# A change to a kernel

A Trainium2 kernel in raw Bass. Each change is traced through the code before it is run; then its result is given, and at the end why.

## The inputs

From the reference program:

~~~python
kernel_name = 'mk_adaln_d1_jaxref_r8_4765b1'
~~~

The reference program's inputs, by name, type and shape:

~~~text
L0_attn_hidden_states: float32 [8, 256, 256]
L0_attn_Wq: float32 [256, 32, 64]
L0_attn_bq: float32 [32, 64]
L0_attn_Wk: float32 [256, 8, 64]
L0_attn_bk: float32 [8, 64]
L0_attn_Wv: float32 [256, 8, 64]
L0_attn_bv: float32 [8, 64]
L0_attn_Wo: float32 [32, 64, 256]
L0_attn_bo: float32 [256]
L0_attn_sinks: float32 [32]
L0_ffn_gate_w: float32 [256, 64]
L0_ffn_bias: float32 [64]
L0_ffn_w_gate: float32 [64, 256, 96]
L0_ffn_w_up: float32 [64, 256, 96]
L0_ffn_w_down: float32 [64, 96, 256]
L0_ffn_ws_gate: float32 [256, 96]
L0_ffn_ws_up: float32 [256, 96]
L0_ffn_ws_down: float32 [96, 256]
L0_c: float32 [8, 256]
L0_wmod: float32 [256, 1536]
~~~

## The kernel

This version passes the check below. Parts that the changes do not touch are left out, as marked.

~~~python
from contextlib import ExitStack
import numpy as np
import concourse.bass as bass
from concourse import mybir
F32, F32R, BF16, U32, I32 = (mybir.dt.float32, mybir.dt.float32r, mybir.dt.bfloat16,
                             mybir.dt.uint32, mybir.dt.int32)
ALU = mybir.AluOpType
ACT = mybir.ActivationFunctionType
AX = mybir.AxisListType
P = 128
B, S, M = 8, 256, 256
H, HKV, D = 32, 8, 64
R = H // HKV
NT = S // P
# ... lines 15 to 21 left out
E, K, F = 64, 6, 96
G, KG = 8, 4
CAP = 2 * (2 * 128 * K // E)
# ... lines 25 to 90 left out
def build(nc, t):
# ... lines 92 to 94 left out
    with ExitStack() as ctx:
# ... lines 96 to 100 left out
        slot_weight = sb("slot_weight", [P, B * NT, K])
# ... lines 102 to 105 left out
        with ExitStack() as c:
            def sa(name, shape, dt=F32):
                return sb(name, shape, dt, c)
            k = dict(
                x=x, ident=ident, slot_index=slot_index, slot_weight=slot_weight,
# ... lines 111 to 128 left out
        experts(nc, t, w, x, ident, slot_index, slot_weight, xbuf, ybuf, mod_dram)
# ... lines 130 to 136 left out
def setup(nc, t, k, late, zero, xbuf, mod_dram):
    with ExitStack() as c:
        def sb(name, shape, dt=F32):
            return c.enter_context(nc.sbuf_tensor(name, shape, dt))
        def sem(name):
            return c.enter_context(nc.semaphore(name))
# ... lines 143 to 160 left out
        small_in, x_in, mod_in = (sem(n) for n in ("small_in", "x_in", "mod_in"))
        w_in = [sem(f"w_in{g}") for g in range(HKV)]
        const_in, zeroed = sem("const_in"), sem("zeroed")
        cond_exp, cond_step, cond_turned, cond_copied = (sem(n) for n in ("cond_exp", "cond_step", "cond_turned", "cond_copied"))
        mod_done, mod_step, mod_out, hi_done, lo_done = (sem(n) for n in ("mod_done", "mod_step", "mod_out", "hi_done", "lo_done"))
        stat_step, std_done, eps_set, neg_done, idr_done = (sem(n) for n in ("stat_step", "std_done", "eps_set", "neg_done", "idr_done"))
# ... lines 167 to 218 left out
        def _(dve):
            link_count = [0]
            def link(ins):
                link_count[0] += 1
                ins.then_inc(cond_step, 1)
# ... lines 224 to 228 left out
            link(nc.vector.tensor_tensor(cond_s[:], cond_e[:], cond[:], ALU.mult))
# ... lines 230 to 244 left out
            nc.vector.tensor_scalar(sign[:], gates, 0.0, 2.0, ALU.is_ge, ALU.mult).then_inc(mod_step, 1)
            nc.vector.scalar_tensor_tensor(size[:], gates, -1.0, gates, ALU.mult, ALU.max).then_inc(mod_step, 1)
# ... lines 247 to 250 left out
            nc.vector.tensor_tensor(gates, size[:], sign[:], ALU.mult).then_inc(mod_step, 2)
# ... lines 252 to 255 left out
            link(nc.vector.tensor_tensor(nwt[:], rstd[:], rstd[:], ALU.mult))
            link(nc.vector.tensor_scalar_add(std[:], mv[:, :, 1], EPS))
            link(nc.vector.tensor_tensor(nwt[:], nwt[:], std[:], ALU.mult))
            link(nc.vector.tensor_scalar(nwt[:], nwt[:], -0.5, 1.5, ALU.mult, ALU.add))
            link(nc.vector.tensor_tensor(rstd[:], rstd[:], nwt[:], ALU.mult))
            link(nc.vector.scalar_tensor_tensor(nmr[:], mv[:, :, 0], -1.0, rstd[:], ALU.mult, ALU.mult))
# ... lines 262 to 285 left out
def attention(nc, t, k, w, late, xbuf, mod_dram):
    x, ident = k["x"], k["ident"]
    tickets = Tickets()
    with ExitStack() as c:
# ... lines 290 to 293 left out
        def sem(name):
            return c.enter_context(nc.semaphore(name))
# ... lines 296 to 349 left out
        match = sb("match", [P, K, E])
        kmiss = sb("kmiss", [P, NT, 8])
        scatter_index = sb("scatter_index", [P, NT, 8], U32)
        has_slot = sb("has_slot", [P, NT, K], BF16)
        any_slot = sb("any_slot", [1, NT, K])
# ... lines 355 to 361 left out
        mod_a_in, mod_b_in, gate_a_in = sem("mod_a_in"), sem("mod_b_in"), sem("gate_a_in")
        preset, h_scaled, h_mult, h_ready, ht_hi_done, ht_ready = (
            sem(n) for n in ("preset", "h_scaled", "h_mult", "h_ready", "ht_hi_done", "ht_ready"))
        proj_done, proj_read, v_read, sin_done, cos_done, roped, qk_hi_done, qk_lo_done, key_again_done = (
            sem(n) for n in ("proj_done", "proj_read", "v_read", "sin_done", "cos_done", "roped", "qk_hi_done", "qk_lo_done", "key_again_done"))
        filled = [sem(f"filled{i}") for i in range(2)]
        drained = [sem(f"drained{i}") for i in range(2)]
        scores_done, row_max_done, neg_max_done, sink_arg_done, probs_done, sink_exp_done = (
            sem(n) for n in ("scores_done", "row_max_done", "neg_max_done", "sink_arg_done", "probs_done", "sink_exp_done"))
        pv_done, denom_done, heads_done, op_done = (sem(n) for n in ("pv_done", "denom_done", "heads_done", "op_done"))
        attn_read, attn_gated, x1_done, norm_step, seed_done, h2_scaled, h2_mult, h2_done = (
            sem(n) for n in ("attn_read", "attn_gated", "x1_done", "norm_step", "seed_done", "h2_scaled", "h2_mult", "h2_done"))
        sg_exp, rs_copied, sg_step, hs_step, shared_gated, x_done = (
            sem(n) for n in ("sg_exp", "rs_copied", "sg_step", "hs_step", "shared_gated", "x_done"))
        route_step, sel_done, pos_copied, scattered, index_done = (
            sem(n) for n in ("route_step", "sel_done", "pos_copied", "scattered", "index_done"))
        slots_flagged, scatters_counted = sem("slots_flagged"), sem("scatters_counted")
# ... lines 379 to 407 left out
        def norm2_modulate(eng, b):
            eng.wait_ge(h2_scaled, 2 * b + 2)
            eng.wait_ge(mod_b_in, 16 * (b + 1))
            eng.tensor_tensor(h2[:], h2[:], mod_b[:, 1:2].to_broadcast((P, NT, M)), ALU.mult).then_inc(h2_mult, 1)
            eng.wait_ge(h2_mult, b + 1)
            eng.tensor_tensor(h2[:], h2[:], mod_b[:, 0:1].to_broadcast((P, NT, M)), ALU.add).then_inc(h2_done, 1)
        @block.sync
        def _(sp):
            def load_a(b):
                sp.dma_start(mod_a[:], mod_dram[bass.ds(b, 1), 0:2].to_broadcast((P, 2, M))).then_inc(mod_a_in, 16)
            def load_gate(b):
                sp.dma_start(gate_a[:], mod_dram[bass.ds(b, 1), 2:3].to_broadcast((P, 1, M))).then_inc(gate_a_in, 16)
            def load_b(b):
                sp.dma_start(mod_b[:], mod_dram[bass.ds(b, 1), 3:6].to_broadcast((P, 3, M))).then_inc(mod_b_in, 16)
# ... lines 422 to 442 left out
        def _(pool):
            def norm_modulate(b):
# ... lines 445 to 449 left out
                nc.gpsimd.tensor_tensor(h_norm[:], h_norm[:], mod_a[:, 1:2].to_broadcast((P, NT, M)), ALU.mult)\
                    .then_inc(h_mult, 1)
                pool.wait_ge(h_mult, b + 1)
                nc.gpsimd.tensor_tensor(h_norm[:], h_norm[:], mod_a[:, 0:1].to_broadcast((P, NT, M)), ALU.add)\
                    .then_inc(h_ready, 2)
            def rope_cos(n, i):
# ... lines 456 to 458 left out
                nc.gpsimd.tensor_tensor(rope_a[:, i].rearrange("p (h d) -> p h d", d=D),
                                        qk_raw[:, i].rearrange("p (h d) -> p h d", d=D),
                                        k["cos"][:, i:i + 1].to_broadcast((P, R + 1, D)), ALU.mult).then_inc(cos_done, 1)
            def rope_add(n, i):
                pool.wait_ge(cos_done, 2 * n + i + 1)
                pool.wait_ge(sin_done, 2 * n + i + 1)
                nc.gpsimd.tensor_tensor(rope_a[:, i], rope_a[:, i], rope_b[:, i], ALU.add).then_inc(roped, 1)
# ... lines 466 to 470 left out
            def residual(b):
                pool.wait_ge(attn_read, b + 1)
                pool.wait_ge(gate_a_in, 16 * (b + 1))
                nc.gpsimd.tensor_tensor(attn[:], attn[:], gate_a[:].to_broadcast((P, NT, M)), ALU.mult)\
                    .then_inc(attn_gated, 1)
                wait_apart(pool, attn_gated, b + 1)
                xb = x[:, bass.ds(b * NT, NT)]
                nc.gpsimd.tensor_tensor(xb, xb, attn[:], ALU.add).then_inc(x1_done, 1)
            def shared_act(b):
                pool.wait_ge(sg_step, 3 * b + 3)
                pool.wait_ge(rs_copied, b + 1)
                nc.gpsimd.tensor_tensor(hs[:], sg[:, :, E:], rs[:, :, E:E + F], ALU.mult).then_inc(hs_step, 1)
                pool.wait_ge(hs_step, 2 * b + 1)
                nc.gpsimd.tensor_tensor(hs[:], hs[:], rs[:, :, E + F:], ALU.mult).then_inc(hs_step, 1)
            def add_shared(b):
                wait_apart(pool, shared_gated, b + 1)
                xb = x[:, bass.ds(b * NT, NT)]
                nc.gpsimd.tensor_tensor(xb, xb, shared[:], ALU.add).then_inc(x_done, 1)
            def scatter_rows(i, j):
                nc.gpsimd.indirect_dma_start(
                    xbuf, bass.IndirectOffsetOnAxis(ap=scatter_index[:, i, j:j + 1], axis=0),
# ... lines 492 to 498 left out
            pairs = [(i, j) for i in range(NT) for j in range(K)]
# ... lines 500 to 533 left out
            def end():
                shared_act(B - 1)
                pool.wait_ge(scatters_counted, 3)
                counts = [pool.value_load(n_scatters[0:1, i:i + 1], min_val=0, max_val=K) for i in range(NT)]
                for i, j in pairs:
                    with pool.If(counts[i] > j):
                        scatter_rows(i, j)
                add_shared(B - 1)
                pool.wait_ge(scattered, 16 * (NT * K * (B - 1) + counts[0] + counts[1]))
            rounds(pool, step, start, end)
        @block.scalar
        def _(act):
# ... lines 546 to 548 left out
            def norm_scale(b):
                if not isinstance(b, int) or b > 0:
                    act.wait_ge(ht_ready, b)
                for i in range(NT):
                    nc.scalar.activation(h_norm[:, i], x[:, bass.ds(b * NT + i, 1)], ACT.Identity,
                                         bias=k["nmr"][:, bass.ds(b * NT + i, 1)],
                                         scale=k["rstd"][:, bass.ds(b * NT + i, 1)]).then_inc(h_scaled, 1)
# ... lines 556 to 569 left out
            def positions_out(section, b, fb):
# ... lines 571 to 576 left out
                act.sem_inc(drained[bank], 1)
# ... lines 578 to 585 left out
            def norm2_scale(b):
                act.wait_ge(norm_step, NORM_STEPS * (b + 1))
                if not isinstance(b, int) or b > 0:
                    act.wait_ge(scattered, 16 * NT * K * b)
                for i in range(NT):
                    nc.scalar.activation(h2[:, i], x[:, bass.ds(b * NT + i, 1)], ACT.Identity,
# ... lines 592 to 656 left out
        def _(dve):
# ... lines 658 to 660 left out
            def ht_low(section, name, b, nb):
# ... lines 662 to 666 left out
                dve.sem_inc(drained[bank], 1)
            def add_bias(n, g, quad, i):
# ... lines 669 to 671 left out
                nc.vector.tensor_tensor(qk_raw[:, i], pj[:, 0:RW], k["bias"][:, g, 0:RW], ALU.add)\
                    .then_inc(proj_read, 1)
                nc.vector.tensor_tensor(v[:, quad, i, 0:D], pj[:, RW:GW], k["bias"][:, g, RW:GW], ALU.add)\
                    .then_inc(v_read, 1)
            def rope_sin(n, i):
# ... lines 677 to 682 left out
                nc.vector.tensor_tensor(b2, q2, sn, ALU.mult).then_inc(sin_done, 1)
# ... lines 684 to 687 left out
            def negate_maxima(n, g, par, i):
                dve.wait_ge(row_max_done, 2 * (2 * n + i) + 2)
                nc.vector.scalar_tensor_tensor(neg_max[:, par, i], row_max[:, par, i], -1.0,
                                               k["neg_sink"][:, g], ALU.mult, ALU.min).then_inc(neg_max_done, 1)
            def sink_exponents(n, g, par):
                dve.wait_ge(neg_max_done, 2 * n + 2)
                nc.vector.tensor_tensor(sink_arg[:, par], neg_max[:, par],
                                        k["sink"][:, g:g + 1].to_broadcast((P, NT, R)), ALU.add)\
                    .then_inc(sink_arg_done, 1)
            def normalise(n, par, i):
# ... lines 698 to 701 left out
                nc.vector.tensor_tensor(d, full[:, :, D:D + 1], sink_exp[:, par, i].unsqueeze(2), ALU.add)\
# ... lines 703 to 706 left out
                nc.vector.tensor_tensor(heads[:, par, i].rearrange("p (h d) -> p h d", d=D), full[:, :, 0:D],
                                        d.to_broadcast((P, R, D)), ALU.mult).then_inc(heads_done, 1)
            def attention_out(b):
# ... lines 710 to 714 left out
                nc.vector.tensor_tensor(attn[:], op[:], k["bo"][:].unsqueeze(1).to_broadcast((P, NT, M)), ALU.add)\
                    .then_inc(attn_read, 1)
            class Chain:
                def __init__(self, semaphore, total):
                    self.semaphore, self.total, self.done = semaphore, total, 0
                def __call__(self, fb, *instructions):
                    for ins in instructions:
                        ins.then_inc(self.semaphore, 1)
# ... lines 723 to 728 left out
            def norm2_stats(b):
# ... lines 730 to 732 left out
                norm(b, *[nc.vector.bn_stats(st2[:, i], x[:, bass.ds(b * NT + i, 1)]) for i in two])
                norm(b, *[nc.vector.bn_aggr(mv2[:, i], st2[:, i]) for i in two])
            def norm2_guess(b):
# ... lines 736 to 738 left out
                norm(b, nc.vector.tensor_scalar(y2[:].bitcast(I32), z2[:].bitcast(I32), -1.0, float(SEED),
                                                ALU.mult, ALU.add))
            def norm2_newton(b):
                norm(b, nc.vector.tensor_tensor(z2[:], y2[:], y2[:], ALU.mult))
                norm(b, nc.vector.scalar_tensor_tensor(z2[:], z2[:], -0.5, var2[:], ALU.mult, ALU.mult))
                norm(b, nc.vector.scalar_tensor_tensor(y2[:], z2[:], 1.5, y2[:], ALU.add, ALU.mult))
            def norm2_shift(b):
                norm(b, nc.vector.scalar_tensor_tensor(nmr2[:], mv2[:, :, 0], -1.0, y2[:], ALU.mult, ALU.mult))
# ... lines 747 to 754 left out
            def release_rs(section, b, fb):
                bank, _, _ = tickets.use(section, "RS", b)
                dve.wait_ge(rs_copied, fb + 1)
                dve.sem_inc(drained[bank], 1)
# ... lines 759 to 761 left out
            def route_bests(fb):
                pick(fb, nc.vector.tensor_tensor(sbias[:], sg[:, :, 0:E], k["r_bias"][:].unsqueeze(1).to_broadcast((P, NT, E)), ALU.add))
                pick(fb, *[nc.vector.max(top2[:, i, g], sbias[:, i, g * 8:g * 8 + 8]) for i in two for g in range(G)])
            def route_groups(fb):
                pick(fb, nc.vector.tensor_tensor(gscore[:, :, 0:G], top2[:, :, :, 0], top2[:, :, :, 1], ALU.add))
# ... lines 767 to 769 left out
            def route_candidates(fb):
                pick(fb, nc.vector.tensor_tensor(gmask[:], grep[:, :, 0:G], gscore[:, :, 0:G], ALU.not_equal))
                pick(fb, nc.vector.tensor_scalar(gneg[:], gmask[:], -1.0, BIG, ALU.add, ALU.mult),
                     nc.vector.tensor_tensor(each(cand), each(sbias), gmask[:].unsqueeze(3).to_broadcast(full), ALU.mult))
                pick(fb, nc.vector.tensor_tensor(each(cand), each(cand), gneg[:].unsqueeze(3).to_broadcast(full), ALU.add))
            def route_experts(fb):
                pick(fb, *[nc.vector.max(etop[:, i], cand[:, i]) for i in two])
                pick(fb, nc.vector.memset(etop[:, :, K:], -BIG))
                pick(fb, *[nc.vector.match_replace(erep[:, i], etop[:, i], cand[:, i], -2.0 * BIG) for i in two])
                pick(fb, nc.vector.tensor_tensor(erep[:], erep[:], cand[:], ALU.not_equal))
                pick(fb, nc.vector.tensor_tensor(each(sel), each(erep), gmask[:].unsqueeze(3).to_broadcast(full), ALU.mult))
                dve.sem_inc(sel_done, 1)
            def route_weights(fb):
                pick(fb, nc.vector.tensor_tensor(weight[:], sg[:, :, 0:E], sel[:], ALU.mult))
                pick(fb, nc.vector.tensor_reduce(wsum[:], weight[:], AX.X, ALU.add))
                pick(fb, nc.vector.reciprocal(wsum[:], wsum[:]))
                pick(fb, nc.vector.scalar_tensor_tensor(weight[:], weight[:], ROUTE_SCALE,
                                                        wsum[:].unsqueeze(2).to_broadcast((P, NT, E)), ALU.mult, ALU.mult))
            def route_slots(fb):
                dve.wait_ge(pos_copied, fb + 1)
                pick(fb, nc.vector.scalar_tensor_tensor(valid[:], pos[:], float(CAP), sel[:], ALU.is_lt, ALU.mult),
                     nc.vector.tensor_tensor(key[:], pos[:], k["slot_base"][:].unsqueeze(1).to_broadcast((P, NT, E)), ALU.add),
                     nc.vector.tensor_tensor(taken[:], taken[:], sel[:, 0], ALU.add))
                pick(fb, nc.vector.tensor_tensor(key[:], key[:], valid[:], ALU.mult),
                     nc.vector.tensor_tensor(weight[:], weight[:], valid[:], ALU.mult),
                     nc.vector.tensor_tensor(taken[:], taken[:], sel[:, 1], ALU.add))
                pick(fb, *[nc.vector.max(ktop[:, i], key[:, i]) for i in two])
            def route_index(fb):
                if not isinstance(fb, int) or fb > 0:
                    dve.wait_ge(scattered, 16 * NT * K * fb)
                pick(fb, nc.vector.tensor_scalar(kmiss[:], ktop[:], 0.0, 1.0e6, ALU.is_equal, ALU.mult))
                pick(fb, nc.vector.scalar_tensor_tensor(kmiss[:], ktop[:], -1.0, kmiss[:], ALU.add, ALU.add))
                pick(fb, nc.vector.tensor_copy(scatter_index[:], kmiss[:]),
                     nc.vector.tensor_copy(k["slot_index"][:, bass.ds(fb * NT, NT)], kmiss[:]))
                dve.sem_inc(index_done, 1)
            def count_scatters():
                nc.vector.tensor_scalar(has_slot[:], kmiss[:, :, 0:K], float(SLOTS), None, ALU.is_lt).then_inc(slots_flagged, 1)
                bank = await_full(dve, "end", "COUNT", 0)
                nc.vector.tensor_scalar(any_slot[:], tb[bank][0:1, 0:NT * K].rearrange("o (i k) -> o i k", i=NT), 0.0, None,
                                        ALU.is_gt).then_inc(scatters_counted, 1)
                dve.wait_ge(scatters_counted, 1)
                dve.sem_inc(drained[bank], 1)
                nc.vector.tensor_reduce(counts_f[:], any_slot[:], AX.X, ALU.add).then_inc(scatters_counted, 1)
                dve.wait_ge(scatters_counted, 2)
                nc.vector.tensor_copy(n_scatters[:], counts_f[:]).then_inc(scatters_counted, 1)
            def route_match(fb, i):
                wide = (P, K, E)
                pick(fb, nc.vector.tensor_tensor(match[:], key[:, i:i + 1].to_broadcast(wide),
                                                 ktop[:, i, 0:K].unsqueeze(2).to_broadcast(wide), ALU.is_equal))
                pick(fb, nc.vector.tensor_tensor(match[:], match[:], weight[:, i:i + 1].to_broadcast(wide), ALU.mult))
                pick(fb, nc.vector.tensor_reduce(k["slot_weight"][:, bass.ds(fb * NT + i, 1)], match[:].unsqueeze(1),
                                                 AX.X, ALU.add))
            def shared_out(section, b, fb):
# ... lines 823 to 825 left out
                nc.vector.tensor_tensor(shared[:], tb[bank][:, :].rearrange("p (i m) -> p i m", i=NT),
                                        mod_b[:, 2:3].to_broadcast((P, NT, M)), ALU.mult).then_inc(shared_gated, 1)
                dve.wait_ge(shared_gated, fb + 1)
                dve.sem_inc(drained[bank], 1)
# ... lines 830 to 931 left out
        def _(pe):
# ... lines 933 to 1126 left out
                pe.wait_ge(preset, 1)
                turn_norm("start", "H", 0, 0)
                for n in range(2):
                    for i in range(NT):
                        project(0, n, n, i)
                for i in range(NT):
                    turn_q("start", f"Q{i}", 0, 0, 0, i)
                turn_k("start", "KT", 0, 0, 0)
                for name in ("Q1", "KT"):
                    await_drained(pe, "start", name, 0)
            def end():
                turn_norm2("end", 0, B - 1)
                router("end", 0)
                turn_shared("end", 0, B - 1)
                shared_down("end", 0)
                positions("end", 0, B - 1)
                pe.wait_ge(slots_flagged, 1)
                bank = claim("end", "COUNT", 0)
                nc.tensor.matmul(tb[bank][0:1, 0:NT * K], k["ones_b"][:, 0:1], has_slot[:].rearrange("p i k -> p (i k)"),
                                 start=True, stop=True).then_inc(filled[bank], 1)
            rounds(pe, step, start, end)
NORM_STEPS = 2 * NT + 3 + 3 * 3 + 1
ROUTE_STEPS = (1 + NT * G) + (1 + NT + 1 + NT) + (1 + 2 + 1) + (NT + 1 + NT + 1 + 1) + 4 \
    + (3 + 3 + NT) + (1 + 1 + 2) + 3 * NT
CHUNK = 4
CS = CHUNK * CAP
RING = 4
NCHUNK = E // CHUNK
HALF = CS // 2
PAIR_ROWS = P // 2
def expert_weights(nc, ctx, base, end):
    w = dict(gate_up=[], down=[],
             gate_up_in=[ctx.enter_context(nc.semaphore(f"gate_up_in{i}")) for i in range(RING)],
             down_in=[ctx.enter_context(nc.semaphore(f"down_in{i}")) for i in range(RING)])
    at = base
    for r in range(RING):
        w["gate_up"].append(nc.alloc_sbuf_tensor_at(f"w_gate_up{r}", [P, 2, CHUNK, KM * F], F32, offset=at))
        at += 2 * CHUNK * KM * F * 4
        w["down"].append(nc.alloc_sbuf_tensor_at(f"w_down{r}", [F, CHUNK, M], F32, offset=at))
        at += CHUNK * M * 4
    assert at <= end
    return w
def load_gate_up(sp, t, w, a, r):
    e = bass.ds(a * CHUNK, CHUNK)
    for u, name in enumerate(("w_gate", "w_up")):
        sp.dma_start(w["gate_up"][r][:, u], t[name].rearrange("e (p k) f -> p e (k f)", k=KM)[:, e])\
            .then_inc(w["gate_up_in"][r], 16)
def load_down(sp, t, w, a, r):
    sp.dma_start(w["down"][r][:], t["w_down"].rearrange("e f m -> f e m")[:, bass.ds(a * CHUNK, CHUNK)])\
        .then_inc(w["down_in"][r], 16)
def experts(nc, t, w, x, ident, slot_index, slot_weight, xbuf, ybuf, mod_dram):
    with ExitStack() as c:
        def sb(name, shape, dt=F32):
            return c.enter_context(nc.sbuf_tensor(name, shape, dt))
        def sem(name):
            return c.enter_context(nc.semaphore(name))
        rows = sb("rows", [HALF, RING, 2, M])
        rows_t = sb("rows_t", [P, 2, KM, CS + PAIR_ROWS - CAP])
        ex = sb("ex", [P, 2, CHUNK // 2, F])
        hid = sb("hid", [P, 2, CHUNK // 2, F])
        hid_t = sb("hid_t", [F, 2, CHUNK // 2, P])
        out_rows = sb("out_rows", [P, 2, CHUNK // 2, M])
        has_slot = sb("all_has_slot", [P, B * NT, K], BF16)
        ones = sb("ones", [P, 1], BF16)
        any_slot = sb("all_any_slot", [1, B * NT, K])
        n_gathers = sb("n_gathers", [1, B * NT])
        n_gathers_i = sb("n_gathers_i", [1, B * NT], I32)
        arrived = sb("arrived", [1, B // 2, 2])
        n_arrivals = sb("n_arrivals", [1, B // 2, 2], I32)
        gathered = sb("gathered", [P, 2, NT, K, M])
        index = sb("index", [P, 2, NT, 8], U32)
        wts = sb("wts", [P, 2, NT, K])
        total = sb("total", [P, 2, NT, M])
        gate = sb("gate", [P, B, M])
        result = sb("result", [P, 2, NT, M])
        pt, pg, ph, pd = ([c.enter_context(nc.psum_tensor(f"{n}{i}", [P, 512], F32)) for i in range(2)]
                          for n in ("pt", "pg", "ph", "pd"))
        rows_in = [sem(f"rows_in{i}") for i in range(RING)]
        turned, turned_out, hidden_done, exp_done, act_step, hid_done, hid_turned, hid_t_done, down_done = (
            sem(n) for n in ("turned", "turned_out", "hidden_done", "exp_done", "act_step", "hid_done", "hid_turned",
                             "hid_t_done", "down_done"))
        out_done, padded, stored = sem("out_done"), sem("padded"), [sem(f"stored{i}") for i in range(2)]
        flagged, counted, count_step = sem("flagged"), sem("counted"), sem("count_step")
        gate_in, cleared, picked, sum_step, result_done = (
            sem(n) for n in ("gate_in", "cleared", "picked", "sum_step", "result_done"))
        gathered_in, written, summed = ([sem(f"{n}{i}") for i in range(2)] for n in ("gathered_in", "written", "summed"))
        block = c.enter_context(nc.Block())
        y_rows = ybuf.rearrange("(e two s) m -> two s e m", two=2, s=CAP)
        x_rows = xbuf.rearrange("(a h s) m -> s a h m", h=2, s=HALF)
        def chunks(eng, step):
            for r in range(RING):
                step(r, r)
            with eng.Fori(1, NCHUNK // RING - 1) as i:
                for r in range(RING):
                    step(i * RING + r, r)
            for r in range(RING):
                step(NCHUNK - RING + r, r)
        def exists(a):
            return not isinstance(a, int) or a < NCHUNK
        def is_first(a, n):
            return isinstance(a, int) and a < n
        @block.sync
        def _(sp):
            def load_rows(a, r):
                sp.dma_start(rows[:, r], x_rows[:, bass.ds(a, 1)]).then_inc(rows_in[r], 16)
            def refill(a, r):
                if exists(a + RING):
                    sp.wait_ge(turned, a + 1)
                    load_rows(a + RING, r)
                    sp.wait_ge(hidden_done, a + 1)
                    load_gate_up(sp, t, w, a + RING, r)
                if not is_first(a, 2) and exists(a - 2 + RING):
                    sp.wait_ge(down_done, a - 1)
                    load_down(sp, t, w, a - 2 + RING, (r - 2) % RING)
            for r in range(RING):
                load_rows(r, r)
            sp.dma_start(gate[:], mod_dram[:, 5].unsqueeze(0).to_broadcast((P, B, M))).then_inc(gate_in, 16)
            chunks(sp, refill)
            out = t["out"].rearrange("(t p) m -> p t m", p=P)
            with sp.Fori(0, B // 2) as i:
                for par in range(2):
                    b = i * 2 + par
                    sp.wait_ge(result_done, b + 1)
                    sp.dma_start(out[:, bass.ds(b * NT, NT)], result[:, par]).then_inc(written[par], 16)
            for par in range(2):
                sp.wait_ge(written[par], 16 * B // 2)
        @block.tensor
        def _(pe):
            pe.wait_ge(flagged, 2)
            nc.tensor.matmul(pd[1][0:1, 0:B * NT * K], ones[:], has_slot[:].rearrange("p n k -> p (n k)"),
                             start=True, stop=True).then_inc(counted, 1)
            def loads(a, r):
                return a // RING + 1 if isinstance(a, int) else (a - r) // RING + 1
            def turn_rows(a, r):
                pe.wait_ge(rows_in[r], 16 * loads(a, r))
                if not is_first(a, 2):
                    pe.wait_ge(turned_out, a - 1)
                for m in range(KM):
                    for h in range(2):
                        src = rows[:, r, h].rearrange("s (p k) -> s k p", k=KM)[:, m]
                        last = nc.tensor.transpose(pt[r % 2][:, m * CS + h * HALF:m * CS + (h + 1) * HALF],
                                                   src, ident[0:HALF, 0:HALF])
                last.then_inc(turned, 1)
            def gate_up(a, r):
                par = r % 2
                pe.wait_ge(w["gate_up_in"][r], 32 * loads(a, r))
                pe.wait_ge(turned_out, a + 1)
                if is_first(a, 1):
                    pe.wait_ge(padded, 1)
                if not is_first(a, 2):
                    pe.wait_ge(hid_done, a - 1)
                for pair in range(CHUNK // 2):
                    for m in range(KM):
                        for q in range(2):
                            e = 2 * pair + q
                            last = nc.tensor.matmul(
                                pg[par][q * PAIR_ROWS:(q + 1) * PAIR_ROWS, pair * 2 * F:(pair + 1) * 2 * F]
                                .rearrange("s (u f) -> s u f", u=2),
                                rows_t[:, par, m, e * CAP:e * CAP + PAIR_ROWS],
                                w["gate_up"][r][:, :, e, m * F:(m + 1) * F],
                                start=(m == 0), stop=(m == KM - 1))
                last.then_inc(hidden_done, 1)
            def turn_hidden(a, r):
                par = r % 2
                pe.wait_ge(hid_done, a + 1)
                if not is_first(a, 2):
                    pe.wait_ge(hid_t_done, a - 1)
                for pair in range(CHUNK // 2):
# ... lines 1295 to 1327 left out
        def _(act):
# ... lines 1329 to 1331 left out
                    act.wait_ge(hidden_done, a - 1)
                nc.scalar.activation(rows_t[:, r % 2, :, 0:CS],
                                     pt[r % 2][:, 0:KM * CS].rearrange("p (k s) -> p k s", k=KM), ACT.Copy).then_inc(turned_out, 1)
            def exp_gate(a, r):
                act.wait_ge(hidden_done, a + 1)
                if not is_first(a, 2):
                    act.wait_ge(hid_done, a - 1)
                gates = pg[r % 2][:, 0:CHUNK * F].rearrange("s (p u f) -> s p u f", u=2, f=F)[:, :, 0]
                nc.scalar.activation(ex[:, r % 2], gates, ACT.Exp, scale=-1.0).then_inc(exp_done, 1)
            def hidden_out(a, r):
                act.wait_ge(hid_turned, a + 1)
                if not is_first(a, 2):
                    act.wait_ge(down_done, a - 1)
                nc.scalar.activation(hid_t[:, r % 2].rearrange("f p s -> f (p s)"), ph[r % 2][0:F, 0:CHUNK // 2 * P],
                                     ACT.Copy).then_inc(hid_t_done, 1)
            def out(a, r):
                par = r % 2
                act.wait_ge(down_done, a + 1)
                if not is_first(a, 2):
                    act.wait_ge(stored[par], stores_before(a, r))
                nc.scalar.activation(out_rows[:, par].rearrange("s p m -> s (p m)"), pd[par][:], ACT.Copy)\
                    .then_inc(out_done, 1)
                act.wait_ge(out_done, a + 1)
                pairs = bass.ds(a * (CHUNK // 2), CHUNK // 2)
                for q in range(2):
                    act.dma_start(y_rows[q, :, pairs], out_rows[q * PAIR_ROWS:q * PAIR_ROWS + CAP, par])\
                        .then_inc(stored[par], 16)
            def step(a, r):
                if exists(a + 2):
                    exp_gate(a + 2, (r + 2) % RING)
                if exists(a + 3):
                    rows_out(a + 3, (r + 3) % RING)
                if exists(a + 1):
                    hidden_out(a + 1, (r + 1) % RING)
                out(a, r)
            for a in range(3):
                rows_out(a, a)
                if a < 2:
                    exp_gate(a, a)
            hidden_out(0, 0)
            chunks(act, step)
        @block.vector
        def _(dve):
            nc.vector.memset(rows_t[:, :, :, CS:], 0.0).then_inc(padded, 1)
            nc.vector.memset(ones[:], 1.0).then_inc(flagged, 1)
            nc.vector.tensor_scalar(has_slot[:], slot_index[:, :, 0:K], float(SLOTS), None, ALU.is_lt).then_inc(flagged, 1)
            dve.wait_ge(counted, 1)
            nc.vector.tensor_scalar(any_slot[:].rearrange("o n k -> o (n k)"), pd[1][0:1, 0:B * NT * K], 0.0, None,
                                    ALU.is_gt).then_inc(count_step, 1)
            dve.wait_ge(count_step, 1)
            nc.vector.tensor_reduce(n_gathers[:], any_slot[:], AX.X, ALU.add).then_inc(count_step, 1)
            dve.wait_ge(count_step, 2)
            nc.vector.tensor_scalar_max(n_gathers[:, 0:2 * NT], n_gathers[:, 0:2 * NT], 1.0).then_inc(count_step, 1)
            dve.wait_ge(count_step, 3)
            nc.vector.tensor_copy(n_gathers_i[:], n_gathers[:]).then_inc(count_step, 1)
            nc.vector.tensor_reduce(arrived[:].rearrange("o i p -> o (i p)"),
                                    n_gathers[:].rearrange("o (b n) -> o b n", n=NT), AX.X, ALU.add).then_inc(count_step, 1)
            for i in range(1, B // 2):
                dve.wait_ge(count_step, 4 + i)
                nc.vector.tensor_tensor(arrived[:, i], arrived[:, i], arrived[:, i - 1], ALU.add).then_inc(count_step, 1)
            dve.wait_ge(count_step, 4 + B // 2)
            nc.vector.tensor_scalar_mul(n_arrivals[:], arrived[:], 16.0).then_inc(count_step, 1)
            dve.wait_ge(count_step, 5 + B // 2)
            def hidden(a, r):
                par = r % 2
                dve.wait_ge(exp_done, a + 1)
                nc.vector.tensor_scalar_add(ex[:, par], ex[:, par], 1.0).then_inc(act_step, 1)
                dve.wait_ge(act_step, 3 * a + 1)
                nc.vector.reciprocal(ex[:, par], ex[:, par]).then_inc(act_step, 1)
                dve.wait_ge(act_step, 3 * a + 2)
                both = pg[par][:, 0:CHUNK * F].rearrange("s (p u f) -> s p u f", u=2, f=F)
                nc.vector.tensor_tensor(ex[:, par], ex[:, par], both[:, :, 0], ALU.mult).then_inc(act_step, 1)
                dve.wait_ge(act_step, 3 * a + 3)
                if not is_first(a, 2):
                    dve.wait_ge(hid_turned, a - 1)
                nc.vector.tensor_tensor(hid[:, par], ex[:, par], both[:, :, 1], ALU.mult).then_inc(hid_done, 1)
            def step(a, r):
                if exists(a + 2):
                    hidden(a + 2, (r + 2) % RING)
            hidden(0, 0)
            hidden(1, 1)
            chunks(dve, step)
# ... lines 1414 to 1419 stand in the diff
                dve.wait_ge(gathered_in[par], arrivals)
                for j in range(K):
# ... lines 1422 to 1432 stand in the diff
                                        ALU.mult).then_inc(sum_step, 1)
                dve.wait_ge(sum_step, STEPS * (b + 1))
                if not isinstance(i, int):
                    dve.wait_ge(written[par], 16 * i)
                nc.vector.tensor_tensor(result[:, par], total[:, par], x[:, bass.ds(b * NT, NT)], ALU.add)\
                    .then_inc(result_done, 1)
            for par in range(2):
                combine(par, par, 0)
            with dve.Fori(1, B // 2) as i:
                for par in range(2):
                    combine(i * 2 + par, par, i)
        @block.gpsimd
        def _(pool):
            nc.gpsimd.memset(gathered[:], 0.0).then_inc(cleared, 1)
            pool.wait_ge(cleared, 1)
            pool.wait_ge(count_step, 4)
            for par in range(2):
                pool.wait_ge(stored[par], 32 * NCHUNK // 2)
            def gather_rows(par, n, j):
                nc.gpsimd.indirect_dma_start(
                    gathered[:, par, n, j], None, ybuf,
                    bass.IndirectOffsetOnAxis(ap=index[:, par, n, j:j + 1], axis=0),
                    bounds_check=SLOTS - 1, oob_is_err=False).then_inc(gathered_in[par], 16)
            def gather(b, par, i):
                if not isinstance(i, int):
                    pool.wait_ge(summed[par], i)
                nc.gpsimd.tensor_copy(index[:, par], slot_index[:, bass.ds(b * NT, NT)]).then_inc(picked, 1)
                wait_alone(pool, picked, b + 1, cleared)
                for n in range(NT):
                    count = pool.value_load(n_gathers_i[0:1, bass.ds(b * NT + n, 1)], min_val=0, max_val=K)
                    if isinstance(i, int):
                        gather_rows(par, n, 0)
                    for j in range(1 if isinstance(i, int) else 0, K):
                        with pool.If(count > j):
                            gather_rows(par, n, j)
            for par in range(2):
                gather(par, par, 0)
            with pool.Fori(1, B // 2) as i:
                for par in range(2):
                    gather(i * 2 + par, par, i)
def constants():
    half = D // 2
    inv = (1.0 / np.float32(150000.0) ** (np.arange(half, dtype=np.float32) * 2.0 / D)).astype(np.float32)
    angle = np.arange(S, dtype=np.float32)[:, None] * inv[None, :]
    scale = np.float32(D ** -0.25)
    cos, sin = np.cos(angle) * scale, np.sin(angle) * scale
    tiles = lambda a: np.ascontiguousarray(a.reshape(NT, P, D).transpose(1, 0, 2)).astype(np.float32)
    i, j = np.arange(P)[:, None], np.arange(P)[None, :]
    mask = np.stack([np.where(P + j - i > WINDOW, NEG, 0.0), np.where(P + i - j > WINDOW, NEG, 0.0)], 1)
    return {
        "cos": tiles(np.concatenate([cos, cos], 1)), "sin": tiles(np.concatenate([-sin, sin], 1)),
        "ident": np.eye(P, dtype=np.float32), "tri": (i < j).astype(np.float32), "mask": mask.astype(np.float32),
        "slot_base": (np.arange(E) * CAP + 1).astype(np.float32)[None, :],
    }
def kernel(**inputs):
    import concourse.bacc as bacc
    from concourse.bass_utils import run_bass_kernel_spmd
    a = {n: np.asarray(v) for n, v in inputs.items()}
    turn = lambda w: np.concatenate([w[..., 0::2], w[..., 1::2]], -1)
    wq = turn(a["L0_attn_Wq"]).reshape(M, HKV, QW)
    wk, wv = turn(a["L0_attn_Wk"]), a["L0_attn_Wv"]
    bq = turn(a["L0_attn_bq"]).reshape(HKV, QW)
    bk, bv = turn(a["L0_attn_bk"]), a["L0_attn_bv"]
    arrays = {
        "x": a["L0_attn_hidden_states"].reshape(B * S, M),
        "wqkv": np.concatenate([wq, wk, wv], -1).transpose(1, 0, 2),
        "bias": np.concatenate([bq, bk, bv], -1).reshape(1, HKV * GW),
        "wo": a["L0_attn_Wo"].reshape(H * D, M), "bo": a["L0_attn_bo"].reshape(1, M),
        "sinks": a["L0_attn_sinks"].reshape(1, H),
        "w_router": np.concatenate([a["L0_ffn_gate_w"], a["L0_ffn_ws_gate"], a["L0_ffn_ws_up"]], -1),
        "ws_down": a["L0_ffn_ws_down"], "r_bias": a["L0_ffn_bias"].reshape(1, E),
        "w_gate": a["L0_ffn_w_gate"], "w_up": a["L0_ffn_w_up"], "w_down": a["L0_ffn_w_down"],
        "c": a["L0_c"], "wmod": a["L0_wmod"],
        **constants(),
    }
    nc = bacc.Bacc("TRN2", target_bir_lowering=False, num_devices=1)
    feed, t = {}, {}
    for name, value in arrays.items():
        value = np.ascontiguousarray(value)
        feed[f"in_{name}"] = value
        t[name] = nc.dram_tensor(f"in_{name}", value.shape, mybir.dt.from_np(value.dtype), kind="ExternalInput").ap()
    t["out"] = nc.dram_tensor("out", [B * S, M], F32, kind="ExternalOutput").ap()
    build(nc, t)
    got = run_bass_kernel_spmd(nc, [feed], core_ids=[0])
    return got.results[0]["out"].reshape(B, S, M)
~~~

## The check

Each version is built for the chip and then run in the instruction-level simulator with its race detector on. The run must end, and the outputs must be finite and agree with the reference within bounds. A version can fail by a data race, a semaphore race, a deadlock, NaN or inf, wrong values, a read of memory that it has not written, or a refusal by the build. The simulator fills memory that was never written with NaN and refuses most reads of bytes that still belong to an earlier tile.

## Change 1, to the kernel above

~~~diff
--- before.py
+++ after.py
@@ -1414,6 +1414,7 @@
             dve.wait_ge(gate_in, 16)
             STEPS = 1 + NT * K + 1
             def combine(b, par, i):
+                counts = [dve.value_load(n_gathers_i[0:1, bass.ds(b * NT + n, 1)], min_val=0, max_val=K) for n in range(NT)]
                 nc.vector.tensor_copy(wts[:, par], slot_weight[:, bass.ds(b * NT, NT)]).then_inc(sum_step, 1)
                 dve.wait_ge(sum_step, STEPS * b + 1)
                 arrivals = dve.value_load(n_arrivals[0:1, bass.ds(i, 1), par], min_val=16, max_val=16 * NT * K * B)
@@ -1422,11 +1423,13 @@
                     for n in range(NT):
                         out, g, wt = total[:, par, n], gathered[:, par, n, j], wts[:, par, n, j:j + 1]
                         if j == 0:
-                            ins = nc.vector.tensor_scalar(out, g, wt, None, ALU.mult)
-                        else:
+                            nc.vector.tensor_scalar(out, g, wt, None, ALU.mult).then_inc(sum_step, 1)
+                            continue
+                        with dve.If(counts[n] > j):
                             dve.wait_ge(sum_step, STEPS * b + 1 + NT * (j - 1) + n + 1)
-                            ins = nc.vector.scalar_tensor_tensor(out, g, wt, out, ALU.mult, ALU.add)
-                        ins.then_inc(sum_step, 1)
+                            nc.vector.scalar_tensor_tensor(out, g, wt, out, ALU.mult, ALU.add).then_inc(sum_step, 1)
+                        with dve.Else():
+                            dve.sem_inc(sum_step, 1)
                 dve.wait_ge(sum_step, STEPS * b + 1 + NT * K)
                 dve.sem_inc(summed[par], 1)
                 nc.vector.tensor_tensor(total[:, par], total[:, par], gate[:, bass.ds(b, 1)].to_broadcast((P, NT, M)),
~~~

### Trace

1. Hunks in order.
 - Hunk 1 adds `counts = [dve.value_load(n_gathers_i[0:1, bass.ds(b * NT + n, 1)] ...) for n in range(NT)]` at the head of `combine`: two register loads from an SBUF row on the vector queue.
 - Hunk 2 keeps the j == 0 `tensor_scalar` with its `sum_step` increment. For j ≥ 1 the wait and the `scalar_tensor_tensor` go under `dve.If(counts[n] > j)`; a new `dve.Else()` does `dve.sem_inc(sum_step, 1)`. Memory: `total`, `gathered`, `wts`; semaphore: `sum_step`. Shapes do not change.

2. Is `n_gathers_i` written before the new load? `count_step` rises: flag compare 1, reduce 2, clamp 3, `tensor_copy(n_gathers_i[:], n_gathers[:])` 4, `arrived` 5, three prefix adds 6 to 8, `n_arrivals` 9. With B = 8 the setup ends with `dve.wait_ge(count_step, 5 + B // 2)`, which is 9, so every one of those increments has arrived. Indices: b*NT + n is 0 or 1 for the first trip, at most 7*2+1 = 15, and the row has 16 entries. The load is closed by that wait.

3. Does skipping a term alter the sum? A skipped j has no token in the tile with a real slot, by the compare with `SLOTS` that feeds the counts. The weight of such a term comes from `match` times `weight`, after `weight` was multiplied by `valid`. A missing slot has key 0, which matches only experts whose `key` was zeroed by the same `valid`, so its weight is 0. Leaving out 0 times finite data changes nothing; `gathered` is cleared by the memset. Arithmetic is not the trouble.

4. Totals on `sum_step`: the copy of `wts` gives 1, then NT*K = 12, by either branch, then the gate multiply 1. STEPS = 1 + 12 + 1 = 14, so totals agree on every path. `dve.wait_ge(sum_step, STEPS * b + 1 + NT * K)` needs all 13 of the trip, so `summed` and the gate multiply are safe. No wait asks for more than is given, so no deadlock.

5. Are the waits inside the chain still exact? The wait is `STEPS * b + 1 + NT * (j - 1) + n + 1`. Before the change all twelve increments were attached to vector instructions and came at their completion. Now some come from `dve.sem_inc`, a sequencer instruction. The Trainium skill's PSUM page says that the sequencer waits only for earlier instructions to be dispatched, so such an increment can fire while they are in flight. The printed code agrees in its habits: before `dve.sem_inc(drained[bank], 1)` stands `dve.wait_ge(shared_gated, fb + 1)`. The new Else has no wait.

6. By hand, relative to STEPS*b + 1, with counts 3 and 6. Order: j0n0, j0n1, j1n0, j1n1, j2n0, j2n1 are real. j2n1 waits for 2*1+1+1 = 4 and is issued, with j2n0 perhaps still running. Next j3n0 takes Else and adds 1 at once. j3n1 waits for 2*2+1+1 = 6. Five completions and the early increment make 6 while j2n1 still writes `total[:, par, 1]`. j3n1 reads that as `out`. The Vector page warns that the pipeline drain does not make such a same-engine read safe. So a wait can be met by the wrong increment.

7. The other way, counts 6 and 1: j1n0 waits 1 and issues; j1n1 adds 1 early; j2n0 waits 3. j0n0, j0n1 and the early one make 3 before j1n0 completes. The same fault appears on `total[:, par, 0]`.

8. Do counts of a pair differ in the data? CAP is 48, and `taken` carries use from batch to batch. One batch brings 256*6/64 = 24 rows per expert on average, so experts fill around the second batch and unevenly. Early tiles have count near 6, late ones 0. Equal zero counts are harmless, since only the final wait remains; in between, tiles with shrinking, unequal counts are to be expected. Equal intermediate counts are harmless too, as all real steps come first.

9. `dve.Else()` as a spelling is not settled by the printed code, where only `pool.If` appears; no fault is claimed from it.

10. Weighing: loads, totals and values hold. The weak place is the unordered `dve.sem_inc(sum_step, 1)` beside completion increments on a semaphore whose intermediate values order reads of `total`. The forecast is a semaphore race, with the read of `total` as its data-race consequence.

Verdict before the run: it fails with a semaphore race (chance of passing: 13 in 100).

### Result

The version failed with a data race.

~~~text
RaceCondition: Single-core race (core 0)
READ(total) without proper synchronization with prior op WRITE(total) which is DVE instruction #2104, but this READ is only synchronized with DVE instructions through #2103.
Prior Instruction I-10511 : DVE TensorScalarPtr wait:S[sum_step]>=R[DVE_tmp_10508] out=[dt.float32@total_set+256:[[1024, 128], [1, 256]]] in=[dt.float32@gathered_set+1792:[[6144, 128], [1, 256]], dt.float32@wts_set+7:[[24, 128], [1, 1]], dt.float32@total_set+256:[[1024, 128], [1, 256]]] op0=AluOpType.mult reverse0=False op1=AluOpType.add reverse1=False apply_transpose=False is_tensor_scalar_addr=False is_scalar_tensor_tensor=True is_tensor_tensor_scan=False negate_second_output=False  update:S[sum_step]++1
Current Instruction I-10529 : DVE TensorScalarPtr wait:S[sum_step]>=R[DVE_tmp_10526] out=[dt.float32@total_set+256:[[1024, 128], [1, 256]]] in=[dt.float32@gathered_set+2048:[[6144, 128], [1, 256]], dt.float32@wts_set+8:[[24, 128], [1, 1]], dt.float32@total_set+256:[[1024, 128], [1, 256]]] op0=AluOpType.mult reverse0=False op1=AluOpType.add reverse1=False apply_transpose=False is_tensor_scalar_addr=False is_scalar_tensor_tensor=True is_tensor_tensor_scan=False negate_second_output=False  update:S[sum_step]++1
~~~

## Trying a fix

Steps 5 and 6 found it. Offsets `gathered_set+1792` and `+2048` make the prior WRITE #2104 j=1, n=1 and the READ j=2, n=1 of `total`, ordered only through #2103. The skipped j=2, n=0 incremented early. The `Else` must wait for every earlier increment.

~~~diff
--- before.py
+++ after.py
@@ -1430,4 +1430,5 @@
                             nc.vector.scalar_tensor_tensor(out, g, wt, out, ALU.mult, ALU.add).then_inc(sum_step, 1)
                         with dve.Else():
+                            dve.wait_ge(sum_step, STEPS * b + 1 + NT * j + n)
                             dve.sem_inc(sum_step, 1)
                 dve.wait_ge(sum_step, STEPS * b + 1 + NT * K)
~~~

Before term (j, n) exactly 1 + NT * j + n increments of the trip have been issued, so the new wait is reachable and leaves none in flight when the `Else` increments. Every real term's wait then again counts the write it needs. Totals stay at 14 per trip. The remaining risks are a refusal over extra register expressions, or a fault in later trips that the first race hid; both look small. Chance of passing: 88 in 100.

The patched version passed the check.

The run confirms that waiting for all `NT * j + n` earlier term increments before the `Else` increments removes the reported race and leaves every wait reachable; the patched version was not run on a chip. The patch cures the fault and keeps the skip. "The `Else` must wait" is too strong: raising the real branch's wait to `STEPS * b + 1 + NT * j + n` would also do by the same count, though that version was not run. Given up: a skipped term now waits for the term before it.

## Why change 1 failed

A wait for a count orders a read only if no other increment can stand in for the write it needs. The rule rests on the code's arithmetic and on the account of sequencer increments in the Trainium skill's PSUM page. Before the change every `sum_step` increment was attached to a vector instruction of one in-order queue, so the same numbers were exact.

Chip harm is unclear: the Vector page measured stale same-engine reads, but not this full-width pattern with branches between.

The trace in hindsight. Steps 5 to 7 reached the mechanism, and their numbers recount correctly: 6 in step 6, and 3 in step 7. Step 10 named the wrong class: "The forecast is a semaphore race, with the read of `total` as its data-race consequence." It assumed, without checking, that the early increment is itself what gets reported first. The printed code has every `sum_step` increment and wait on the vector queue; what lacks order is the read of `total[:, par, n]` against the preceding write, which the trace had already followed. The patched version still mixes `dve.sem_inc(sum_step, 1)` with completion increments on one semaphore, now behind a wait, and passes.

The reported pair needs the later tile of a batch to have the larger count, as in step 6's example. The runs showed no second fault.

To carry over. When a skipped step replaces an instruction's completion increment by a bare `sem_inc` on a semaphore that also counts work still in flight, check whether the bare increment can stand in for a write that a wait must cover. It cannot if it is ordered after that wait, or after the increments that the wait is meant to count. Here, with waits and increments all on one engine, the check named the unordered memory access.
